# A change to a kernel

A Trainium2 kernel in Tile. Each change is traced through the code before it is run; then its result is given, and at the end why.

## The inputs

From the reference program:

~~~python
kernel_name = 'mk_adaln_ffn_d1_seqx_r4_7f282e'
_drawn_inputs = setup_inputs
def setup_inputs(seed: int=0):
    np.random.seed(seed)
    _w = jnp.asarray
    def _rec_inputs():
        import jax
        import jax.numpy as jnp
        _rk = jax.random.key(seed)
        x = -7.109e-05 + 0.9999 * jax.random.normal(jax.random.fold_in(_rk, 1), (32, 64, 1024), jnp.float32)
        _lenS = 64 - jax.random.randint(jax.random.fold_in(_rk, 7), (32,), 0, max(1, 64 // 4) + 1, jnp.int32)
        _lenS2 = 64 - jax.random.randint(jax.random.fold_in(_rk, 8), (32,), 0, max(1, 64 // 4) + 1, jnp.int32)
        itok_B_0_15 = jax.random.randint(jax.random.fold_in(_rk, 11), (32,), 0, 16, jnp.int32)
        return (x, itok_B_0_15)
    x, itok_B_0_15 = _rec_inputs()
    def _L0_cond_setup():
        import jax, jax.numpy as jnp
        import numpy as np
        B, C, T = (64, 64, 1024)
        S, D = (16, 64)
        key = jax.random.key(seed)
        k1, k2, k3 = jax.random.split(key, 3)
        x = jax.random.normal(k1, (B, C, T), dtype=jnp.float32)
        condition = jax.random.randint(k2, (B,), 0, S, dtype=jnp.int64)
        bound = float(np.sqrt(6.0 / C))
        weights = jax.random.uniform(k3, (S, C, D), dtype=jnp.float32, minval=-bound, maxval=bound)
        return {'x': x, 'condition': condition, 'weights': weights}
    _L0_cond_all = _L0_cond_setup()
    _L0_cond_in = {k: v for k, v in _L0_cond_all.items() if k in ('weights',)}
    del _L0_cond_all
    def _L0_ffn_setup():
        import jax, jax.numpy as jnp
        import numpy as np
        B, S, D, F = (4, 512, 1024, 4096)
        key = jax.random.key(seed)
        k = jax.random.split(key, 5)
        scale_in = 1.0 / np.sqrt(D)
        scale_out = 1.0 / np.sqrt(F)
        return {'input': jax.random.normal(k[0], (B, S, D), dtype=jnp.float32), 'inter_w': jax.random.normal(k[1], (D, F), dtype=jnp.float32) * scale_in, 'inter_b': jax.random.normal(k[2], (F,), dtype=jnp.float32) * 0.02, 'output_w': jax.random.normal(k[3], (F, D), dtype=jnp.float32) * scale_out, 'output_b': jax.random.normal(k[4], (D,), dtype=jnp.float32) * 0.02}
    _L0_ffn_all = _L0_ffn_setup()
    _L0_ffn_in = {k: v for k, v in _L0_ffn_all.items() if k in ('inter_w', 'inter_b', 'output_w', 'output_b')}
    del _L0_ffn_all
    return {'x': x, 'itok_B_0_15': itok_B_0_15, 'L0_cond_weights': _L0_cond_in['weights'], 'L0_ffn_inter_w': _L0_ffn_in['inter_w'], 'L0_ffn_inter_b': _L0_ffn_in['inter_b'], 'L0_ffn_output_w': _L0_ffn_in['output_w'], 'L0_ffn_output_b': _L0_ffn_in['output_b']}
def setup_inputs(seed=0):
    import zlib
    import numpy as np
    out = dict(_drawn_inputs(seed))
    spreads = {}
    factors = {'L0_ffn_inter_b': 5.585, 'L0_ffn_output_b': 3.976}
    for name, (base, spread) in spreads.items():
        noise = np.random.default_rng([zlib.crc32(name.encode()), seed]).standard_normal(out[name].shape)
        drawn = base * np.exp(spread * noise) if base else spread * noise
        out[name] = jnp.asarray(drawn.astype(out[name].dtype))
    for name, factor in factors.items():
        out[name] = (out[name] * factor).astype(out[name].dtype)
    return out
~~~

## The kernel

This version passes the check below.

~~~python
from contextlib import ExitStack
import concourse.bass as bass
import concourse.tile as tile
from concourse import mybir
from concourse.bass import ts
from concourse._compat import with_exitstack
F32 = mybir.dt.float32
I32 = mybir.dt.int32
AF = mybir.ActivationFunctionType
ALU = mybir.AluOpType
PSUM = bass.MemoryType.PSUM
@with_exitstack
def kernel_body(
    ctx: ExitStack,
    tc: tile.TileContext,
    x: bass.AP,
    cond: bass.AP,
    cond_w: bass.AP,
    inter_w: bass.AP,
    inter_b: bass.AP,
    output_w: bass.AP,
    output_b: bass.AP,
    out: bass.AP,
):
    nc = tc.nc
    P = 128
    B, C, T = x.shape
    S, _, D = cond_w.shape
    F = inter_w.shape[1]
    assert 2 * C == P and 2 * D == P
    NR = B // 2
    RB = 4
    TB = RB * P
    NTB = NR // RB
    NK = T // P
    FG = 4
    NG = F // (FG * P)
    NH = 512
    NHALF = T // NH
    const = ctx.enter_context(tc.tile_pool(name="const", bufs=1))
    xpool = ctx.enter_context(tc.tile_pool(name="x", bufs=1))
    ypool = ctx.enter_context(tc.tile_pool(name="y", bufs=1))
    w1pool = ctx.enter_context(tc.tile_pool(name="w1", bufs=FG + 1))
    w2pool = ctx.enter_context(tc.tile_pool(name="w2", bufs=FG + 1))
    hpool = ctx.enter_context(tc.tile_pool(name="h", bufs=3))
    ps_y = ctx.enter_context(tc.tile_pool(name="ps_y", bufs=2, space=PSUM))
    ps_h = ctx.enter_context(tc.tile_pool(name="ps_h", bufs=2, space=PSUM))
    ps_o = ctx.enter_context(tc.tile_pool(name="ps_o", bufs=2, space=PSUM))
    cond_sb = const.tile([P, NR], I32, name="cond_sb")
    row_c = const.tile([P, NR], I32, name="row_c")
    rows = const.tile([P, NR], I32, name="rows")
    cond_v = cond.rearrange("(i j) -> j i", j=2)
    for j in range(2):
        half = slice(j * C, (j + 1) * C)
        nc.sync.dma_start(cond_sb[half, :], cond_v[j : j + 1, :].to_broadcast([C, NR]))
        nc.gpsimd.iota(row_c[half, :], [[0, NR]], channel_multiplier=1)
    nc.vector.scalar_tensor_tensor(
        rows, cond_sb, float(C), row_c, op0=ALU.mult, op1=ALU.add
    )
    wsel = const.tile([P, NR, D], F32, name="wsel")
    table = cond_w.rearrange("s c d -> (s c) d")
    for i in range(NR):
        nc.gpsimd.indirect_dma_start(
            out=wsel[:, i, :],
            out_offset=None,
            in_=table,
            in_offset=bass.IndirectOffsetOnAxis(ap=rows[:, i : i + 1], axis=0),
        )
    x_rows = x.rearrange("(i j) c t -> i (j c) t", j=2)
    out_rows = out.rearrange("(i j) c t -> i (j c) t", j=2)
    acc = [xpool.tile([P, T], F32, tag=f"x{i}", name=f"x{i}") for i in range(NR)]
    yT = [ypool.tile([P, NK, TB], F32, tag=f"y{t}", name=f"y{t}") for t in range(NTB)]
    def load_x(tb):
        for i in range(tb * RB, (tb + 1) * RB):
            nc.sync.dma_start(acc[i], x_rows[i])
    w1_v = inter_w.rearrange("(k p) f -> p k f", p=P)
    def load_w1(g):
        tiles = []
        for f in range(g * FG, (g + 1) * FG):
            w = w1pool.tile([P, NK, P], F32, tag="w1", name=f"w1_{f}")
            nc.sync.dma_start(w, w1_v[:, :, ts(f, P)])
            tiles.append(w)
        return tiles
    def load_w2(g):
        tiles = []
        for f in range(g * FG, (g + 1) * FG):
            w = w2pool.tile([P, T], F32, tag="w2", name=f"w2_{f}")
            nc.sync.dma_start(w, output_w[ts(f, P), :])
            tiles.append(w)
        return tiles
    load_x(0)
    w1 = load_w1(0)
    b1 = const.tile([P, F // P], F32, name="b1")
    nc.sync.dma_start(b1, inter_b.rearrange("(f p) -> p f", p=P))
    b2 = const.tile([P, T], F32, name="b2")
    nc.sync.dma_start(b2, output_b[None, :].to_broadcast([P, T]))
    load_x(1)
    w2 = load_w2(0)
    for tb in range(2, NTB):
        load_x(tb)
    def mix(tb):
        for k in range(NK):
            py = ps_y.tile([P, 2, NH], F32, tag="py", name=f"py_{tb}_{k}")
            for r in range(RB):
                i = tb * RB + r
                for j in range(2):
                    half = slice(j * C, (j + 1) * C)
                    nc.tensor.matmul(
                        py[:, j, ts(r, D)],
                        acc[i][half, ts(k, P)],
                        wsel[half, i, :],
                        start=True,
                        stop=True,
                    )
            nc.vector.tensor_copy(
                yT[tb][:, k, :].rearrange("p (r j d) -> p j r d", r=RB, j=2),
                py[:, :, : RB * D].rearrange("p j (r d) -> p j r d", r=RB),
            )
        for i in range(tb * RB, (tb + 1) * RB):
            nc.gpsimd.tensor_add(acc[i], acc[i], b2)
    def hidden(g, tb):
        h = hpool.tile([P, FG, TB], F32, tag="h", name=f"h_{g}_{tb}")
        for f in range(FG):
            ph = ps_h.tile([P, TB], F32, tag="ph", name=f"ph_{g}_{tb}_{f}")
            for k in range(NK):
                nc.tensor.matmul(
                    ph,
                    w1[f][:, k, :],
                    yT[tb][:, k, :],
                    start=(k == 0),
                    stop=(k == NK - 1),
                )
            nc.scalar.activation(
                h[:, f, :],
                ph,
                AF.Gelu_apprx_tanh,
                bias=b1[:, g * FG + f : g * FG + f + 1],
            )
        return h
    def output(g, tb, h, w2):
        for r in range(RB):
            i = tb * RB + r
            for n in range(NHALF):
                po = ps_o.tile([P, NH], F32, tag="po", name=f"po_{g}_{i}_{n}")
                for f in range(FG):
                    nc.tensor.matmul(
                        po,
                        h[:, f, ts(r, P)],
                        w2[f][:, ts(n, NH)],
                        start=(f == 0),
                        stop=(f == FG - 1),
                    )
                a = acc[i][:, ts(n, NH)]
                nc.vector.tensor_tensor(a, po, a, ALU.add)
            if g == NG - 1:
                nc.sync.dma_start(out_rows[i], acc[i])
    pending = None
    for g in range(NG):
        if g > 0:
            w1, w2 = load_w1(g), load_w2(g)
        for tb in range(NTB):
            if g == 0:
                mix(tb)
            h = hidden(g, tb)
            if pending is not None:
                output(*pending)
            pending = (g, tb, h, w2)
    output(*pending)
_INS = [
    "x",
    "itok_B_0_15",
    "L0_cond_weights",
    "L0_ffn_inter_w",
    "L0_ffn_inter_b",
    "L0_ffn_output_w",
    "L0_ffn_output_b",
]
_OUTS = [((32, 64, 1024), "float32")]
def kernel(**inputs):
    import numpy as _np
    import concourse.bacc as _bacc
    import concourse.tile as _tile
    from concourse import mybir as _mybir
    from concourse.bass_utils import run_bass_kernel_spmd as _run
    nc = _bacc.Bacc("TRN2", target_bir_lowering=False, num_devices=1)
    arrays, args = {}, []
    for name in _INS:
        a = _np.ascontiguousarray(inputs[name])
        arrays[f"in_{name}_dram"] = a
        args.append(
            nc.dram_tensor(
                f"in_{name}_dram", a.shape, _mybir.dt.from_np(a.dtype), kind="ExternalInput"
            ).ap()
        )
    for i, (shape, dtype) in enumerate(_OUTS):
        dt = _mybir.dt.from_np(_np.dtype(dtype))
        args.append(nc.dram_tensor(f"out_{i}_dram", shape, dt, kind="ExternalOutput").ap())
    with _tile.TileContext(nc) as tc:
        kernel_body(tc, *args)
    r = _run(nc, [arrays], core_ids=[0])
    got = tuple(r.results[0][f"out_{i}_dram"] for i in range(len(_OUTS)))
    return got[0]
~~~

## The check

Each version is built for the chip and then run in the instruction-level simulator with its race detector on. The run must end, and the outputs must be finite and agree with the reference within bounds. A version can fail by a data race, a semaphore race, a deadlock, NaN or inf, wrong values, a read of memory that it has not written, or a refusal by the build. The simulator fills memory that was never written with NaN and refuses most reads of bytes that still belong to an earlier tile. Tile gives a tile its slot at its first write; tiles of one tag take their slots in the order in which the code first writes them, while other ready work may be reordered; a deadlock over slots is found when the kernel is built. The race detector takes semaphore waits and drains, with what follows from them, as order. Queue order serves between TensorE's matmuls and transposes, except in the row-tile case below; on another engine it does not order a compute instruction's write after an earlier compute instruction's read, whatever the distance. It also counts as data races, when nothing orders them, two engines on one PSUM bank and 32-partition quadrant, reads included; two matmuls from different row tiles of one tiling mode into one bank and quadrant; and two Pool instructions in which different Q7 cores both read or both write the same 16 partitions, the cores being counted from each operand's start partition. A wait on an engine's compute instruction covers its earlier compute instructions. Most reads of SBUF or PSUM bytes last written under another tensor's name are refused, padding included.

## Change 1, to the kernel above

~~~diff
--- before.py
+++ after.py
@@ -35,7 +35,7 @@
     NK = T // P
     FG = 4
     NG = F // (FG * P)
-    NH = 512
+    NH = 256
     NHALF = T // NH
     const = ctx.enter_context(tc.tile_pool(name="const", bufs=1))
     xpool = ctx.enter_context(tc.tile_pool(name="x", bufs=1))
~~~

### Trace

1. The diff has one hunk: `NH` goes from 512 to 256. It touches `NHALF = T // NH` (2 becomes 4), the shape of `py` (`[P, 2, NH]`, pool `ps_y`, tag "py"), the shape of `po` (`[P, NH]`, pool `ps_o`, tag "po"), and the slices `ts(n, NH)` of `w2[f]` and `acc[i]`. No SBUF tile changes size.

2. Constants: B=32, C=64, T=1024, D=64, F=4096, NR=16, RB=4, TB=512, NTB=4, NK=8, FG=4, NG=8.

3. Layout of `py`. Before: `[128, 2, 512]` fp32 is 4096 bytes per partition, two banks. `py[:, 0, :]` starts at byte 0 (first bank) and `py[:, 1, :]` at byte 2048 (second bank). After: `[128, 2, 256]` fp32 is 2048 bytes, exactly one bank. `py[:, 0, :]` covers bytes 0-1023 and `py[:, 1, :]` covers bytes 1024-2047 of that same bank.

4. Bounds in `mix`. The write is `py[:, j, ts(r, D)]`. r=0 gives columns 0:64, r=1 gives 64:128, r=3 gives 192:256. The limit is now 256, so the last slice fits exactly. The read `py[:, :, : RB * D]` is columns 0:256 for both j, all written by the 8 matmuls. Nothing is out of range and nothing is unwritten.

5. Row tiles of these matmuls. The operands are `acc[i][half, ts(k, P)]` and `wsel[half, i, :]` with `half = slice(j * C, (j + 1) * C)`. For j=0 both start at SBUF partition 0 with K=64; for j=1 both start at partition 64 with K=64. The Trainium skill, "TensorE: Matmul & The Clock Gate", states that the row position of a matmul's tile follows the start partition of its SBUF operands. So j=0 is row tile 0 and j=1 is row tile 64, both in one tiling mode (K=64, M=128). The output `py[:, ...]` spans partitions 0-127, all four quadrants, for both.

6. First trips by hand: g=0, tb=0, k=0, tile `py_0_0`.
 - r=0, j=0: row tile 0 writes bytes 0-255.
 - r=0, j=1: row tile 64 writes bytes 1024-1279, same bank, same quadrants.
 - r=1, j=0: row tile 0 writes bytes 256-511.
 - r=3, j=1, the last of the tile: row tile 64 writes bytes 1792-2047.
 The pattern repeats for a middle trip (tb=1, k=4) and for the last (tb=3, k=7), alternating over the two slots of `ps_y`.

7. Does anything order the j=0 and j=1 matmuls? They are adjacent in the TensorE queue. Their columns are disjoint, so no data dependency links them, and no wait or drain stands between them in the loop. Tile serialises same-bank pairs of two different engines, but gives two TensorE instructions queue order only, and the check does not accept queue order across row tiles. The Trainium skill, "PSUM — Partial Sum Buffer", states that different row tiles may not access one bank at the same time, that software must synchronise them, and that disjoint addresses in one bank and quadrant still collide. The old `NH = 512` was what kept the two row tiles in separate banks. With 256 the second matmul of `mix(0)` conflicts with the first, on every schedule.

8. Written-bits in `py`. Every matmul has `start=True, stop=True`, so each clears the bank's bits and overwrites its own columns. Clearing leaves the other columns' data intact and nothing accumulates, so the shared bank gives no value fault through the bits.

9. `output`. `po` is `[128, 256]` fp32, 1024 bytes, padded to one bank, so the two slots hold separate banks. n runs 0..3: `ts(n, 256)` gives 0:256, 256:512, 512:768 and 768:1024, covering T for `w2[f]` and `acc[i]`. The group f=0..3 starts with `start=(f == 0)`, has K=128 and a single row tile, and is alone in its tile. `nc.vector.tensor_tensor(a, po, a, ALU.add)` reads the 256 written columns, has one PSUM input and never touches the padding. The store `nc.sync.dma_start(out_rows[i], acc[i])` at g=7 follows all four adds through Tile's tracking of `acc[i]`.

10. Space and slots. PSUM use falls from 2×2 + 2 + 2 = 8 banks to 2 + 2 + 2 = 6. Each `po` slot is freed by its own vector add, so four allocations per row instead of two add no cycle. N=256 and N=64 are within the 512 limit, which leaves no ground for a build refusal.

11. Weighing. The `output` path, the bounds and the space all close. One fault remains: matmuls from row tiles 0 and 64 write one PSUM bank and the same quadrants with only queue order between them. It is certain on every schedule and comes at the second matmul of `mix(0)`, before any output exists. The forecast is a data race.

Verdict before the run: it fails with a data race (chance of passing: 5 in 100).

### Result

The version failed with a data race.

~~~text
PsumBankConflict: PSUM bank conflict (core 0): PE WRITE(py_0_0_195) and the earlier PE WRITE(py_0_0_195) both use PSUM bank 0, partitions 0-31, and nothing orders them: the earlier instruction is PE instruction #1 and engine PE is only synchronized with PE instructions through #0. PSUM collision: two Tensor Engine matmuls from different row tiles (stationary operands at SBUF partitions 0 and 64, tiling mode 64x128) write the same PSUM bank quadrant (partitions 0-127 and 0-127) without ordering. The PE array runs different row tiles of one tiling mode concurrently; on trn2 this is NRT error 1004 (PSUM_COLLISION) at 4 or more fp32 columns per matmul and silently wrong sums at 1-2 columns.
Prior Instruction I-196 :  PE Matmult wait:S[DMASW0_49]>=16 out=[dt.float32@py_0_0_195_set:[[512, 128], [1, 64]]] in=[dt.float32@wsel_90_set:[[1024, 64], [1, 64]], dt.float32@x0_139_set:[[1024, 64], [1, 128]]] start_tensor_calc=True stop_tensor_calc=True tile_size=(64, 128) tile_position=(0, 0) 
Current Instruction I-197 :  PE Matmult out=[dt.float32@py_0_0_195_set+256:[[512, 128], [1, 64]]] in=[dt.float32@wsel_90_set+65536:[[1024, 64], [1, 64]], dt.float32@x0_139_set+65536:[[1024, 64], [1, 128]]] start_tensor_calc=True stop_tensor_calc=True tile_size=(64, 128) tile_position=(64, 0) 
~~~

## Trying a fix

Step 7 found this fault: I-196 at tile_position=(0, 0) and I-197 at (64, 0) are its j=0 and j=1 matmuls, and the +256 elements leave `py_0_0_195` in bank 0. Each `j` plane of `py` needs its own 512-column bank, whatever `NH` is.

~~~diff
--- before.py
+++ after.py
@@ -101,5 +101,5 @@
     def mix(tb):
         for k in range(NK):
-            py = ps_y.tile([P, 2, NH], F32, tag="py", name=f"py_{tb}_{k}")
+            py = ps_y.tile([P, 2, TB], F32, tag="py", name=f"py_{tb}_{k}")
             for r in range(RB):
                 i = tb * RB + r
~~~

`TB` is 512, so the j=1 plane starts 2048 bytes on, in the next bank, and row tiles 0 and 64 never share one. The slice `:RB * D` still reads only the 256 written columns. PSUM returns to 4 + 2 + 2 = 8 banks, exactly full, as in the passing kernel. `NH = 256` stays for `output`, whose four column slices cover `T`; a fault hidden there is the small remaining risk. Chance of passing: 96 in 100.

The patched version passed the check.

The run confirms the cure in the simulator (the patched version was not run on a chip): the `j` planes are back in separate banks and no wait is added. The four-piece `output` passed as well. The patch gives up the smaller `py` and its two spare banks, so PSUM is full again. The width now rests on `TB` being 512, so a smaller `RB` would need a fixed bank width there.

## Why change 1 failed

The rule is in the Trainium skill, "PSUM — Partial Sum Buffer": two row tiles of one tiling mode must not write one bank and quadrant at once, disjoint columns included, and software has to order them. Before the change `NH = 512` put `py[:, 1, :]` in the second bank. A chip would be harmed (not run): these matmuls write 64 fp32 columns, and error 1004 comes from 4 columns up.

The trace in hindsight. Step 7 decided it, resting on step 3 (`py` shrinks to one bank) and step 5 (row tiles 0 and 64). The patched version keeps the four 256-column pieces of the output matmuls, which bears out step 9 in the simulator. Step 8, on written-bits in a bank shared by both planes, was not tested: the race stopped the first run at the second matmul, and the patched version separates the planes again. The run of the patched version showed no second fault.

To carry over. When a width constant changes, list every PSUM tile it sizes and recompute which bank each slice falls in. Where matmuls of one tiling mode with operands starting at different SBUF partitions (different row tiles) write one tile, check that they still land in separate banks or in separate 32-partition quadrants, or are ordered by a wait or a drain.
